# A change to a kernel

A Trainium2 kernel in raw Bass. Each change is traced through the code before it is run; then its result is given, and at the end why.

## The inputs

The reference program's inputs, by name, type and shape:

~~~text
x: float32 [2, 512, 1024]
ctx_4096: float32 [2, 1024, 1024]
L0_attn_Wqkv: float32 [1024, 768]
L0_attn_bqkv: float32 [768]
L0_attn_Wo: float32 [256, 1024]
L0_attn_bo: float32 [1024]
L0_xattn_x1_scale: float32 [1]
L0_xattn_x1_zp: float32 [1]
L0_xattn_x2_scale: float32 [1]
L0_xattn_x2_zp: float32 [1]
L0_ffn_c1_w: float32 [16, 1024]
L0_ffn_c2_w: float32 [3584, 16]
L0_ffn_w1: float32 [3584, 1024]
L0_ffn_w2t: float32 [3584, 1024]
~~~

## The kernel

This version passes the check below. Parts that the changes do not touch are left out, as marked.

~~~python
from contextlib import ExitStack
import concourse.bass as bass
from concourse import mybir
P = 128
F32 = mybir.dt.float32
F32R = mybir.dt.float32r
BF16 = mybir.dt.bfloat16
ALU = mybir.AluOpType
ACT = mybir.ActivationFunctionType
AX = mybir.AxisListType
KB = 1024
BANK = 512
U1_BANK = 4
RING = 6
EPS = 1e-5
WARM = 44
FLOOR = -2.0 ** 120
ROUND = 12582912.0
QMAX = 255.0
# ... lines 20 to 28 stand in the diff
    jobs += [("PT", 1, i) for i in range(4)]
    jobs += both("WO", 0) + both("WO", 1) + both("O", 1)
    for t in range(2, 6):
        jobs += both("WO", t)
    jobs += both("CB", 0) + both("WO", 6) + both("XA", 0) + both("WO", 7) + both("XA", 1) + both("CB", 1)
    for t in range(2, 7):
        jobs += both("XA", t)
    jobs += both("T3", 0) + both("T3", 1) + both("XA", 7)
    for t in range(2, 6):
        jobs += both("T3", t)
    jobs += [("U", 0)] + both("T3", 6) + both("T3", 7)
    return jobs
# ... lines 41 to 53 left out
HI_KINDS = ("T1", "Q", "V", "PT", "O", "T3")
def nth(*job):
    return JOBS.index(job)
def last_in(b):
    return max(n for n in range(NJ) if n % RING == b)
def nth_hi(*job):
# ... lines 60 to 66 stand in the diff
    TB = NT // NB
    KD = D // P
    HD = wqkv.shape[3]
    DC = HD // P
    RANK = c1.shape[2]
    SLOTS = P // RANK
    BLK = 64
    NG = c2.shape[0]
    GH = c2.shape[2]
    GJ = GH // P
    SB = TB * P
    SCALE = 1.0 / 16.0
    assert (D, NT, HD, GH, SB, HD ** 0.5) == (1024, 8, 256, BANK // 2, BANK, 1 / SCALE)
    base = (nc.sbuf_base + 31) // 32 * 32
    def at(name, kb, shape, dt):
        t = nc.alloc_sbuf_tensor_at(name, shape, dt, offset=base + int(kb * KB))
        size = 2 if dt == BF16 else 4
        for d in shape[1:]:
            size *= d
        assert base + int(kb * KB) + size <= nc.sbuf_usable_end, name
        return t
# ... lines 88 to 93 stand in the diff
    q_hi, q_lo, k_hi, k_lo, v_hi, v_lo = (
        [at(f"{n}{b}", 144 + 24 * b + 4 * i, [P, TB, HD] if n[0] == "v" else [P, DC, SB], F32R) for b in range(NB)]
        for i, n in enumerate(("q_hi", "q_lo", "k_hi", "k_lo", "v_hi", "v_lo")))
    xn = at("xn", 192, [P, 2, D], F32)
    ctx_raw = at("ctx_raw", 48, [P, 2, D], F32)
    ctx_slot = [ctx_raw[:, 0, :], ctx_raw[:, 1, :], xn[:, 0, :], xn[:, 1, :]]
    probs = at("probs", 56, [P, TB, SB], F32)
    q2 = [at("q2_0", 32, [P, KD, D], BF16), at("q2_1", 96, [P, KD, D], BF16)]
    pT_hi = at("pT_hi", 64, [P, TB, SB], F32R)
    pT_lo = at("pT_lo", 72, [P, TB, SB], F32R)
    oT_hi = [at(f"oT_hi{b}", kb, [P, DC, SB], F32R) for b, kb in enumerate((80, 56))]
    oT_lo = [at(f"oT_lo{b}", kb, [P, DC, SB], F32R) for b, kb in enumerate((84, 60))]
# ... lines 106 to 117 left out
    H = KD // 2
# ... lines 119 to 139 left out
    bo_b = at("bo_b", 200, [P, D], F32)
# ... lines 141 to 149 left out
    id_f = small("id_f", [P, P], F32)
# ... lines 151 to 159 left out
    rstd = small("rstd", [P, NT], F32)
    nmr = small("nmr", [P, NT], F32)
# ... lines 162 to 176 left out
    with ExitStack() as ctx:
# ... lines 178 to 181 left out
        row_sum = {rnd: score_bank[0][:, (4 + rnd) * NT:(5 + rnd) * NT] for rnd in (1, 2)}
        u_bank = [bank[nth("U", 0) % RING], bank[U1_BANK]]
        c1_wide = c1_raw[:, :, :].rearrange("p k (o r) -> p k o r", o=1)
        q1T_bank = bank[7][:, :].bitcast(BF16)
        def sem(name):
# ... lines 187 to 192 stand in the diff
        Wo_loaded = sem("Wo_loaded")
        c1_loaded = sem("c1_loaded")
        c2_loaded = sem("c2_loaded")
        r_loaded = [sem(f"r_loaded{i}") for i in range(4)]
        w2_loaded = [sem(f"w2_loaded{j}") for j in range(2)]
# ... lines 198 to 203 left out
        mm_done = sem("mm_done")
        hi_done = sem("hi_done")
        bank_free = sem("bank_free")
        vec = sem("vec")
        mv_done = sem("mv_done")
        mean_ready = sem("mean_ready")
        var_done = sem("var_done")
        normed3 = sem("normed3")
        eps_ready = sem("eps_ready")
        root_table = sem("root_table")
# ... lines 214 to 219 stand in the diff
        W_lo_done = sem("W_lo_done")
        bo_added = sem("bo_added")
        nbias_ready = sem("nbias_ready")
        exp_done = sem("exp_done")
        Wo_hi_done = sem("Wo_hi_done")
# ... lines 225 to 261 left out
        unit_done = sem("unit_done")
        unit_added = sem("unit_added")
        def job_bank(*job):
            return bank[nth(*job) % RING]
        def job_pair(kind, a):
# ... lines 267 to 272 stand in the diff
            return t if rnd == 1 else TB + t
        def value_halves(b, i):
            first, second = (bank[7], job_bank("V", b, i)) if (b, i) == (0, 0) else 2 * (job_bank("V", b, i),)
            return first[:, 0:HD], second[:, HD:2 * HD]
        NU = 2 * NT
# ... lines 278 to 312 left out
        def _(sp):
            def load_x(*tiles):
                for t in tiles:
                    sp.dma_start(x[:, t, :], x_in[t]).then_inc(x_loaded[t], 16)
            def load_W(i, *halves):
                for h in halves:
                    k = slice(h * KD // 2, (h + 1) * KD // 2)
                    sp.dma_start(W_raw[:, i, k, :], wqkv[i][:, k, :]).then_inc(W_loaded[i][h], 16)
            load_x(0, 1)
            load_W(W_ORDER[0], 0, 1)
            load_x(2, 3)
            load_W(W_ORDER[1], 0, 1)
            for dst, src in ((bqk_s[:, :], bqk), (bv_b[:, :], bv.partition_broadcast(P)),
                             (bo_b[:, :], bo.partition_broadcast(P))):
                sp.dma_start(dst, src).then_inc(bias_loaded, 16)
# ... lines 328 to 336 stand in the diff
                sp.dma_start(ctx_slot[i % 4], ctx_in[i]).then_inc(ctx_loaded[i % 4], 16)
            def load_r(g, i):
                r, a = divmod(i, 2)
                sp.dma_start(raws[i][:, :, :].rearrange("p k m -> p (k m)"),
                             w1[g * GJ + r][:, a * BANK:(a + 1) * BANK]).then_inc(r_loaded[i], 16)
            def load_w2(g, j):
                sp.dma_start(w2_raw[:, j, :], w2[g * GJ + j]).then_inc(w2_loaded[j], 16)
            def load_c2(g):
                for i in range(SLOTS):
                    sp.dma_start(c2_raw[RANK * i:RANK * (i + 1), :], c2[g]).then_inc(c2_loaded, 16)
            sp.wait_ge(mm_done, nth("V", 1, 1) + 1)
            sp.dma_start(c1_raw[:, :, :], c1).then_inc(c1_loaded, 16)
            sp.wait_ge(mm_done, nth("O", 1, 1) + 1)
# ... lines 350 to 353 left out
            sp.wait_ge(mm_done, nth("CB", 1, 1) + 1)
            load_c2(0)
            sp.wait_ge(c2_done, 1)
            load_c2(1)
            def next_group(g, last):
                sp.wait_ge(hid_done, g * 4 + 4)
                for i in (2, 3, 0, 1):
                    load_r(g + 1, i)
                if not last:
                    sp.wait_ge(c2_done, g + 2)
                    load_c2(g + 2)
                sp.wait_ge(unit_done, g * NU + NU)
# ... lines 366 to 370 left out
            for p in range(1, NU - 2, 2):
                t = tile_order(NG - 1)[p // 2]
                sp.wait_ge(unit_added, (NG - 1) * NU + p + 1)
                sp.dma_start(out[t], x[:, t, :]).then_inc(stored, 16)
            t = tile_order(NG - 1)[NT - 1]
            for n in range(2):
                c = slice(n * BANK, (n + 1) * BANK)
                sp.wait_ge(unit_added, (NG - 1) * NU + NU - 1 + n)
                sp.dma_start(out[t][:, c], x[:, t, c]).then_inc(stored, 16)
            sp.wait_ge(stored, 16 * (NT + 1))
        @block.gpsimd
        def _(pool):
            nc.gpsimd.memset(id_f[:, :], 0.0).then_inc(ident_zeroed, 1)
            pool.wait_ge(ident_zeroed, 1)
            nc.gpsimd.affine_select(out=id_f[:, :], in_=id_f[:, :], compare_op=ALU.not_equal, fill=1.0,
                                    base=0, pattern=[[-1, P]], channel_multiplier=1).then_inc(ident_ready, 1)
            for n, i in enumerate(W_ORDER):
                for h in range(2):
                    if (n, h) == (0, 0):
                        pool.wait_ge(V_hi_done, 1)
                    else:
                        pool.wait_ge(W_hi_done, 2 * n + h)
                    k = slice(h * KD // 2, (h + 1) * KD // 2)
# ... lines 394 to 402 stand in the diff
                        pool.wait_ge(bo_added, NT)
                    pool.wait_ge(q2_done, KD * (b + 1))
                else:
                    pool.wait_ge(summing, b * (KD - 2) + i - 1)
                add = q2_sum[b][:, :].bitcast(F32) if i > 1 else q2[b][:, 0, :]
                nc.gpsimd.tensor_tensor(q2_sum[b][:, :], add, q2[b][:, i, :],
                                        ALU.add).then_inc(q2_summed if i == KD - 1 else summing, 1)
            def cut_Wo():
                pool.wait_ge(Wo_hi_done, 1)
                nc.gpsimd.tensor_tensor(Wo_lo[:, :, :], Wo_raw[:, :, :], Wo_hi[:, :, :].bitcast(F32),
                                        ALU.subtract).then_inc(Wo_lo_done, 1)
            for i in range(NB * KD):
                pool.wait_ge(ctx_rounded, i + 1)
                if i == KD:
                    add_q2(0, 1)
                    add_q2(0, 2)
                    pool.wait_ge(mm_done, nth("Q", 1, 3) + 1)
                nc.gpsimd.tensor_scalar(q2[i // KD][:, i % KD, :], ctx_slot[i % 4], -(ROUND + CENTRE), 1.0,
                                        ALU.add, ALU.mult).then_inc(q2_done, 1)
# ... lines 422 to 427 left out
            add_q2(0, 7)
            pool.wait_ge(c1_hi_done, 1)
            odd = c1_cut[:, :, :, :].rearrange("p k (a s) r -> p k a s r", s=2)[:, :, :, 1, :]
            nc.gpsimd.tensor_tensor(odd, c1_wide.to_broadcast([P, KD, SLOTS // 2, RANK]), odd.bitcast(F32),
                                    ALU.subtract).then_inc(c1_done, 1)
# ... lines 433 to 439 stand in the diff
                pool.wait_ge(rstd_ready, nth_chain(2, t) + 1)
                if t >= 4:
                    pool.wait_ge(mm_done, nth("T3", t - 4, 1) + 1)
                nc.gpsimd.tensor_scalar(xn3[t % 4][:, :], x[:, t, :], rstd[:, t:t + 1], nmr[:, t:t + 1], ALU.mult,
                                        ALU.add).then_inc(normed3, 1)
            def lo_A(g, i, raw, hi, lo):
                pool.wait_ge(A_hi_done, cuts_before(g) + (i + 1))
                nc.gpsimd.tensor_tensor(lo[:, :, :], raw[:, :, :], hi[:, :, :].bitcast(F32), ALU.subtract).then_inc(A_lo_done, 1)
            def lo_w2(g, j):
                pool.wait_ge(w2_hi_done, g * GJ + (j + 1))
                nc.gpsimd.tensor_tensor(w2_lo[:, j, :], w2_raw[:, j, :], w2_hi[:, j, :].bitcast(F32), ALU.subtract).then_inc(w2_lo_done, 1)
# ... lines 451 to 473 left out
            def lo_T(n, half):
                pool.wait_ge(T_hi_done, 2 * (1, 2, 4, 3).index(n) + half + 1)
                k = slice(2 * half, 2 * half + 2)
                nc.gpsimd.tensor_tensor(T_lo[n][:, k, :], T_raw[n][:, k, :], T_hi[n][:, k, :].bitcast(F32),
                                        ALU.subtract).then_inc(T_lo_done, 1)
# ... lines 479 to 536 left out
        def _(act):
            def roots(rnd, t):
# ... lines 539 to 542 left out
                else:
                    act.wait_ge(mv_done, s.stop if rnd == 0 else NT + s.stop - TB)
                nc.scalar.activation(sdev[:, s], var[rnd][:, s] if on_act(rnd, t) else mv[:, s, 1], ACT.Sqrt, bias=eps,
                                     scale=4.0).then_inc(sdev_ready, 1)
            def variance(rnd, t):
# ... lines 548 to 551 left out
                nc.scalar.activation(spread[:, n % 2, :], x[:, t, :], ACT.Square, bias=mean32[rnd][:, t:t + 1],
                                     scale=1.0 / 32.0, accum_out=var[rnd][:, t:t + 1]).then_inc(var_done, 1)
            def norm(rnd, t):
                act.wait_ge(rstd_ready, nth_chain(rnd, t) + 1)
                if rnd == 0 and t >= 2:
                    act.wait_ge(mm_done, nth("T1", t - 2, 1) + 1)
                if rnd == 1 and t < 2:
                    act.wait_ge(q2_done, 2 * KD - 1 + t)
                if rnd == 1 and t >= 2:
                    act.wait_ge(q1_done, t - 1)
                dst = xn[:, t % 2, :]
                mul, add = (qmul, qadd) if rnd == 1 else (rstd, nmr)
                func = ACT.Relu if rnd == 1 else ACT.Identity
                nc.scalar.activation(dst, x[:, t, :], func, bias=add[:, t:t + 1],
                                     scale=mul[:, t:t + 1]).then_inc(normed, 1)
            def hi_T(rnd, t, h):
                job = ("T1" if rnd == 0 else "T3", t, h)
                act.wait_ge(mm_done, nth(*job) + 1)
# ... lines 570 to 575 stand in the diff
                nc.scalar.activation(W_hi[:, i, k, :], W_raw[:, i, k, :], ACT.Copy).then_inc(W_hi_done, 1)
            def hi_Q(b, c):
                act.wait_ge(mm_done, nth("Q", b, c) + 1)
                if b == 0 and c == 0:
                    act.wait_ge(bias_loaded, 48)
# ... lines 581 to 583 left out
                nc.scalar.activation(dst[:, c % DC, :], job_bank("Q", b, c)[:, :], ACT.Identity,
                                     bias=bqk_s[:, c:c + 1], scale=1.0).then_inc(hi_done, 1)
            def hi_V(b, i):
                act.wait_ge(vbias_added, 2 * b + i + 1)
                if (b, i) == (0, 0):
                    for s, pv in enumerate(value_halves(0, 0)):
                        last = nc.scalar.activation(v_hi[0][:, s, :], pv, ACT.Copy)
                    last.then_inc(hi_done, 1)
                    return
                nc.scalar.activation(v_hi[b][:, 2 * i:2 * i + 2, :],
                                     job_bank("V", b, i)[:, :].rearrange("p (t d) -> p t d", t=2),
                                     ACT.Copy).then_inc(hi_done, 1)
            def exp(b, i):
                n = b * TB + i
                act.wait_ge(nbias_ready, n + 1)
                if b == 0 and i == 0:
                    act.wait_ge(mm_done, nth("V", 0, 1) + 1)
                if b == 1:
                    act.wait_ge(mm_done, nth("PT", 0, i) + 1)
                nc.scalar.activation(probs[:, i, :], job_bank("S", b, i)[:, :], ACT.Exp, bias=nbias[:, n:n + 1],
                                     scale=SCALE, accum_out=psum_row[:, n:n + 1]).then_inc(exp_done, 1)
            def hi_PT(b, i):
                act.wait_ge(mm_done, nth("PT", b, i) + 1)
                nc.scalar.activation(pT_hi[:, :, i * P:(i + 1) * P],
                                     job_bank("PT", b, i)[:, :].rearrange("p (k m) -> p k m", k=TB),
                                     ACT.Copy).then_inc(hi_done, 1)
            def hi_O(b, c):
                act.wait_ge(mm_done, nth("O", b, c) + 1)
                nc.scalar.activation(oT_hi[b][:, c, :], job_bank("O", b, c)[:, :], ACT.Copy).then_inc(hi_done, 1)
            def scale_ctx(i):
                act.wait_ge(ctx_loaded[i % 4], 16 * (i // 4 + 1))
                nc.scalar.activation(ctx_slot[i % 4], ctx_slot[i % 4], ACT.Relu, bias=qp[:, 3:4],
                                     scale=inv2).then_inc(ctx_scaled, 1)
            def copy_q1T(t):
                act.wait_ge(q1T_done, t + 1)
                if t >= 2:
                    act.wait_ge(mm_done, nth("XA", t - 2, 1) + 1)
                nc.scalar.activation(q1T[:, t % 2, :, :], q1T_bank.rearrange("p (k m) -> p k m", k=KD),
                                     ACT.Copy).then_inc(q1T_copied, 1)
# ... lines 623 to 632 left out
            def hi_A(g, i, src, slot):
                nc.scalar.activation(slot[:, :, :], src[:, :, :], ACT.Copy).then_inc(A_hi_done, 1)
            def plain_hi(g, i):
                if i == 0:
                    if g == 0:
                        act.wait_ge(mm_done, nth("O", 1, 1) + 1)
# ... lines 639 to 642 left out
            def hi_w2(g, j):
                act.wait_ge(w2_loaded[j], g * 16 + 16)
                if isinstance(g, int) and g == 0:
                    act.wait_ge(mm_done, nth("XA", NT - 1, 1) + 1)
                nc.scalar.activation(w2_hi[:, j, :], w2_raw[:, j, :], ACT.Copy).then_inc(w2_hi_done, 1)
            def hi_T_sum(n, half):
                act.wait_ge(T_summing, {1: 3, 2: 8, 4: 12, 3: 17}[n] + {1: 3, 2: 2, 4: 2, 3: 3}[n] * half)
                k = slice(2 * half, 2 * half + 2)
                nc.scalar.activation(T_hi[n][:, k, :], T_raw[n][:, k, :], ACT.Copy).then_inc(T_hi_done, 1)
            def copy_p1(g):
                act.wait_ge(prod_done, fast(g, 4, 0))
                nc.scalar.activation(p1, bank[0][:, :], ACT.Copy).then_inc(p1_copied, 1)
            def hi_u(b):
                if b == 0:
                    act.wait_ge(mm_done, nth("U", 0) + 1)
                else:
                    act.wait_ge(u1_done, 1)
                nc.scalar.activation(u_stack[:, b * SB:(b + 1) * SB], u_bank[b][:, :], ACT.Copy).then_inc(u_hi_done, 1)
# ... lines 661 to 667 left out
            def both(f, *a):
                f(*a, 0)
                f(*a, 1)
# ... lines 671 to 674 left out
            norm(0, 0)
            norm(0, 1)
            both(hi_T, 0, 0)
            hi_W(W_ORDER[0], 1)
            both(hi_T, 0, 1)
            roots(0, 2)
            hi_W(W_ORDER[1], 0)
            norm(0, 2)
            norm(0, 3)
            both(hi_T, 0, 2)
            hi_W(W_ORDER[1], 1)
# ... lines 686 to 705 stand in the diff
            for i in range(4):
                scale_ctx(i)
            for c in range(4):
                hi_Q(1, c)
                scale_ctx(2 * c + 4)
                scale_ctx(2 * c + 5)
            hi_V(1, 0)
# ... lines 713 to 715 left out
            hi_V(1, 1)
            act.wait_ge(mm_done, nth("V", 1, 1) + 1)
            act.dma_start(Wo_raw[:, :, :], wo).then_inc(Wo_loaded, 16)
# ... lines 719 to 722 left out
            nc.scalar.activation(Wo_hi[:, :, :], Wo_raw[:, :, :], ACT.Copy).then_inc(Wo_hi_done, 1)
# ... lines 724 to 732 left out
            nc.scalar.activation(c1_cut[:, :, :, :], c1_wide.to_broadcast([P, KD, SLOTS, RANK]),
                                 ACT.Copy).then_inc(c1_hi_done, 1)
# ... lines 735 to 832 left out
        def _(dve):
            chained = [0]
            def link(ins, off=0):
                chained[0] += 1
                ins.then_inc(vec, 1)
                dve.wait_ge(vec, chained[0] + off)
            def free(ins):
                ins.then_inc(bank_free, 1)
            def stats_of(t, kind=None):
                for n in range(2):
                    if kind:
                        dve.wait_ge(bank_free, nth(kind, t, n) + 1)
                    ins = nc.vector.bn_stats(stats[:, t, 6 * n:6 * n + 6], x[:, t, n * BANK:(n + 1) * BANK])
                link(ins)
                nc.vector.bn_aggr(mv[:, t, :], stats[:, t, :]).then_inc(mv_done, 1)
            def mean_of(rnd, kind, t):
                dve.wait_ge(bank_free, nth(kind, t, 1) + 1)
                nc.vector.tensor_scalar(mean32[rnd][:, t:t + 1], row_sum[rnd][:, t:t + 1], -1.0 / (32 * D), None,
                                        ALU.mult).then_inc(mean_ready, 1)
            def norm_scale(rnd, t):
# ... lines 853 to 862 left out
                if rnd == 1:
                    nc.vector.tensor_scalar(qmul[:, s], rstd_ps[:, s], inv1, None, ALU.mult)
                    link(nc.vector.scalar_tensor_tensor(nmr_ps[:, s], mean, minus, rstd_ps[:, s], ALU.mult, ALU.mult))
                    nc.vector.tensor_scalar(qadd[:, s], nmr_ps[:, s], inv1, qp[:, 1:2], ALU.mult,
                                            ALU.add).then_inc(rstd_ready, 1)
                else:
                    nc.vector.reciprocal(rstd[:, s], root[:, s])
                    nc.vector.scalar_tensor_tensor(nmr[:, s], mean, minus, rstd_ps[:, s], ALU.mult,
                                                   ALU.mult).then_inc(rstd_ready, 1)
            def lo_T(rnd, t, halves=(0, 1)):
                for h in halves:
                    job = ("T1" if rnd == 0 else "T3", t, h)
                    dve.wait_ge(hi_done, nth_hi(*job) + 1)
                    k, m = slice(4 * h, 4 * h + 4), slice((t % TB) * P, (t % TB + 1) * P)
# ... lines 877 to 882 stand in the diff
                free(nc.vector.scalar_tensor_tensor(
                    lo[b][:, c % DC, :], job_bank("Q", b, c)[:, :], bqk_s[:, c:c + 1],
                    hi[b][:, c % DC, :].bitcast(F32), ALU.add, ALU.subtract))
            def lo_V(b, i):
                dve.wait_ge(mm_done, nth("V", b, i) + 1)
                if (b, i) == (0, 0):
                    for pv in value_halves(0, 0):
                        last = nc.vector.tensor_tensor(pv, pv, bv_b[:, :], ALU.add)
                    last.then_inc(vbias_added, 1)
                    dve.wait_ge(hi_done, nth_hi("V", 0, 0) + 1)
                    for s, pv in enumerate(value_halves(0, 0)):
                        last = nc.vector.tensor_tensor(v_lo[0][:, s, :], pv, v_hi[0][:, s, :].bitcast(F32), ALU.subtract)
                    free(last)
                    return
                pv = job_bank("V", b, i)[:, :].rearrange("p (t d) -> p t d", t=2)
                nc.vector.tensor_tensor(
                    pv, pv, bv_b[:, :].rearrange("p (o d) -> p o d", o=1).to_broadcast([P, 2, HD]),
                    ALU.add).then_inc(vbias_added, 1)
                dve.wait_ge(hi_done, nth_hi("V", b, i) + 1)
                free(nc.vector.tensor_tensor(v_lo[b][:, 2 * i:2 * i + 2, :], pv,
                                             v_hi[b][:, 2 * i:2 * i + 2, :].bitcast(F32), ALU.subtract))
            def maxima(b):
                for i in range(TB):
                    n = b * TB + i
                    dve.wait_ge(mm_done, nth("S", b, i) + 1)
                    link(nc.vector.reduce_max(smax[:, n:n + 1], job_bank("S", b, i)[:, :], AX.X))
                    nc.vector.tensor_scalar(nbias[:, n:n + 1], smax[:, n:n + 1], -SCALE, None,
                                            ALU.mult).then_inc(nbias_ready, 1)
# ... lines 911 to 925 left out
            def add_WO(t):
                dve.wait_ge(bo_added, t + 1)
                dve.wait_ge(mm_done, nth("WO", t, 1) + 1)
                if on_act(1, t):
                    nc.vector.scalar_tensor_tensor(x[:, t, :], job_pair("WO", t), pinv[:, t:t + 1], x[:, t, :], ALU.mult,
                                                   ALU.add, accum_out=row_sum[1][:, t:t + 1]).then_inc(bank_free, 2)
                    mean_of(1, "WO", t)
                else:
                    nc.vector.scalar_tensor_tensor(x[:, t, :], job_pair("WO", t), pinv[:, t:t + 1], x[:, t, :], ALU.mult,
                                                   ALU.add).then_inc(bank_free, 2)
            def round_ctx(i):
                r = ctx_slot[i % 4]
                dve.wait_ge(ctx_scaled, i + 1)
# ... lines 939 to 945 stand in the diff
                    dve.wait_ge(mm_done, nth("CB", b, n) + 1)
                    free(nc.vector.tensor_scalar(corr[:, b, n * BANK:(n + 1) * BANK], job_bank("CB", b, n)[:, :],
                                                 cs, None, ALU.mult))
            def row_biases():
                dve.wait_ge(q1_done, NT)
                nc.vector.tensor_scalar(rowbias[:, :], q1_sum[:, :], rb_mul, rb_add, ALU.mult,
                                        ALU.add).then_inc(rowbias_ready, 1)
            def add_XA(t):
                dve.wait_ge(corr_added, t + 1)
                dve.wait_ge(mm_done, nth("XA", t, 1) + 1)
                nc.vector.scalar_tensor_tensor(x[:, t, :], job_pair("XA", t), s12, x[:, t, :], ALU.mult, ALU.add,
                                               accum_out=row_sum[2][:, t:t + 1]).then_inc(bank_free, 2)
                mean_of(2, "XA", t)
            def lo_u(b):
                dve.wait_ge(u_hi_done, b + 1)
                for q in (1, 3):
                    quarter = slice(32 * q, 32 * q + 32)
                    lo = u_stack[quarter, b * SB:(b + 1) * SB]
                    ins = nc.vector.tensor_tensor(lo, u_bank[b][quarter, :], lo.bitcast(F32), ALU.subtract)
# ... lines 965 to 968 left out
            def cut_c2(g, off=0):
# ... lines 970 to 972 left out
                nc.vector.tensor_tensor(c2_stack[half, :], c2_raw[half, :], c2_stack[half, :].bitcast(F32),
                                        ALU.subtract).then_inc(c2_done, 1)
# ... lines 975 to 988 left out
            def lo_h(g, r, b):
                dve.wait_ge(h_hi_done, g * 4 + (c_order(g).index((r, b)) + 1))
                s = slice(b * SB, (b + 1) * SB)
                nc.vector.scalar_tensor_tensor(h_lo[:, r, s], bank[c_bank(g, r, b)][:, :], 0.0,
                                               h_hi[:, r, s].bitcast(F32), ALU.max, ALU.subtract).then_inc(h_lo_done, 1)
            def add_sum(dst, src, part):
                return nc.vector.tensor_tensor(dst, bank[src][:, :], part, ALU.add).then_inc(sum_done, 1)
# ... lines 996 to 1021 left out
            def add_unit(g, p):
# ... lines 1023 to 1025 left out
                if isinstance(g, int) and g == 0:
# ... lines 1027 to 1029 left out
                    nc.vector.scalar_tensor_tensor(x[:, t, c], bank[unit_banks(g)[p]][:, :], rowbias[:, t:t + 1],
                                                   x[:, t, c], ALU.add, ALU.add).then_inc(unit_added, 1)
                else:
                    nc.vector.tensor_tensor(x[:, t, c], bank[unit_banks(g)[p]][:, :], x[:, t, c],
                                            ALU.add).then_inc(unit_added, 1)
# ... lines 1035 to 1047 left out
            lo_T(0, 0, (0,))
            first_stats(3)
            lo_T(0, 0, (1,))
            norm_scale(0, 2)
            lo_T(0, 1)
            lo_T(0, 2)
            dve.wait_ge(bias_loaded, 48)
# ... lines 1055 to 1070 stand in the diff
            nc.vector.tensor_tensor(s12, qp[:, 0:1], qp[:, 2:3], ALU.mult)
            nc.vector.tensor_scalar(d1, qp[:, 1:2], -1.0, CENTRE, ALU.mult, ALU.add)
            link(nc.vector.tensor_scalar(d2, qp[:, 3:4], -1.0, CENTRE, ALU.mult, ALU.add))
            nc.vector.tensor_tensor(cs, s12, d1, ALU.mult)
            link(nc.vector.tensor_tensor(rb_mul, s12, d2, ALU.mult))
            nc.vector.scalar_tensor_tensor(rb_add, rb_mul, float(D), d1, ALU.mult, ALU.mult).then_inc(qp_ready, 1)
# ... lines 1077 to 1079 left out
            nc.vector.tensor_copy(id_b[:, :], id_f[:, :]).then_inc(id_b_ready, 1)
# ... lines 1081 to 1092 left out
            nc.vector.tensor_scalar(ones_r[:, :], id_f[:, :], 0.0, 1.0, ALU.mult, ALU.add).then_inc(ones_r_ready, 1)
# ... lines 1094 to 1210 left out
        def _(pe):
            def take_bank(*job):
                n = nth(*job)
                if n >= RING:
                    pe.wait_ge(bank_free, n - RING + 1)
            def made(*job):
                pe.wait_ge(bank_free, nth(*job) + 1)
            def split_mm(dst, pairs, between=lambda n: None, open_ended=False):
                for n, ((ah, al), (bh, bl)) in enumerate(pairs):
# ... lines 1220 to 1222 left out
                    last = nc.tensor.matmul(dst, al, bh, start=False, stop=n == len(pairs) - 1 and not open_ended)
                return last
            def transpose_norm(rnd, t):
                if rnd == 2:
                    pe.wait_ge(normed3, t + 1)
                else:
                    pe.wait_ge(normed, t + 1)
                for h in range(2):
                    job = ("T1" if rnd == 0 else "T3", t, h)
                    take_bank(*job)
                    for k in range(4):
                        c = slice((4 * h + k) * P, (4 * h + k + 1) * P)
# ... lines 1235 to 1240 stand in the diff
                for s in range(2):
                    if s == 0:
                        pe.wait_ge(V_hi_done, 1)
                    else:
                        take_bank("V", 0, 0)
                    pe.wait_ge(hi_done, nth_hi("T1", s, 1) + 1)
                    for k in range(KD):
                        if s == 0 and k == KD // 2:
                            pe.wait_ge(W_hi_done, 1)
                        nc.tensor.matmul(out[s], xT_hi[0][:, k, cols[s]], W_hi[:, 2, k, :], start=k == 0, stop=False)
                for h in range(2):
                    pe.wait_ge(W_lo_done, h + 1)
                    for s in range(2):
                        for k in range(h * KD // 2, (h + 1) * KD // 2):
                            nc.tensor.matmul(out[s], xT_hi[0][:, k, cols[s]], W_lo[:, 2, k, :], start=False, stop=False)
                for s in range(2):
                    made("T1", s, 1)
                    for k in range(KD):
                        last = nc.tensor.matmul(out[s], xT_lo[0][:, k, cols[s]], W_hi[:, 2, k, :], start=False,
                                                stop=k == KD - 1)
                    if s == 0:
                        between()
                last.then_inc(mm_done, 1)
            def project_qk(b, c):
                take_bank("Q", b, c)
                if b == 0:
                    pe.wait_ge(W_lo_done, 2 * W_ORDER.index(c // DC) + 2)
                m = slice((c % DC) * P, (c % DC + 1) * P)
                split_mm(job_bank("Q", b, c)[:, :],
                         [((W_hi[:, c // DC, k, m], W_lo[:, c // DC, k, m]), (xT_hi[b][:, k, :], xT_lo[b][:, k, :]))
                          for k in range(KD)]).then_inc(mm_done, 1)
            def project_v(b, i, halfway=lambda: None):
                take_bank("V", b, i)
                def second_half(n):
                    if n == KD // 2:
                        pe.wait_ge(W_lo_done, 2)
                for s in range(2):
# ... lines 1278 to 1283 left out
                    last = split_mm(job_bank("V", b, i)[:, s * HD:(s + 1) * HD],
                                    [((xT_hi[b][:, k, m], xT_lo[b][:, k, m]), (W_hi[:, 2, k, :], W_lo[:, 2, k, :]))
                                     for k in range(KD)], second_half)
                last.then_inc(mm_done, 1)
            def scores(b, i):
# ... lines 1289 to 1292 left out
                split_mm(job_bank("S", b, i)[:, :],
                         [((q_hi[b][:, c, m], q_lo[b][:, c, m]), (k_hi[b][:, c, :], k_lo[b][:, c, :]))
                          for c in range(DC)]).then_inc(mm_done, 1)
            def transpose_probs(b, i):
                take_bank("PT", b, i)
                pe.wait_ge(exp_done, b * TB + i + 1)
                for k in range(TB):
                    last = nc.tensor.transpose(job_bank("PT", b, i)[:, k * P:(k + 1) * P],
                                               probs[:, i, k * P:(k + 1) * P], id_f[:, :])
                last.then_inc(mm_done, 1)
            def mix_values(b, c):
# ... lines 1304 to 1307 left out
                split_mm(job_bank("O", b, c)[:, :],
                         [((v_hi[b][:, k, m], v_lo[b][:, k, m]), (pT_hi[:, k, :], pT_lo[:, k, :]))
                          for k in range(TB)]).then_inc(mm_done, 1)
            def project_out(t):
# ... lines 1312 to 1316 left out
                for n in range(2):
                    take_bank("WO", t, n)
                    c = slice(n * BANK, (n + 1) * BANK)
                    split_mm(job_bank("WO", t, n)[:, :],
                             [((oT_hi[t // TB][:, d, m], oT_lo[t // TB][:, d, m]), (Wo_hi[:, d, c], Wo_lo[:, d, c]))
                              for d in range(DC)]).then_inc(mm_done, 1)
# ... lines 1323 to 1329 left out
            def transpose_q1(t):
# ... lines 1331 to 1333 left out
                for k in range(KD):
                    last = nc.tensor.transpose(q1T_bank[:, k * P:(k + 1) * P], q1[:, t % 4, k * P:(k + 1) * P],
                                               id_b[:, :])
                last.then_inc(q1T_done, 1)
            def quantised_product(t):
# ... lines 1339 to 1343 left out
                for n in range(2):
                    take_bank("XA", t, n)
                    for k in range(KD):
                        last = nc.tensor.matmul(job_bank("XA", t, n)[:, :], q1T[:, t % 2, k, :],
# ... lines 1348 to 1350 left out
            def rank_projection(b, between=lambda n: None):
# ... lines 1352 to 1358 left out
                for k in range(KD):
                    between(k)
                    for part in (xT_hi, xT_lo):
                        last = nc.tensor.matmul(u_bank[b][:, :], c1_cut[:, k].rearrange("p s r -> p (s r)"),
# ... lines 1363 to 1365 left out
            def score_pair(g, n):
# ... lines 1367 to 1378 left out
                for s in range(2):
                    t = 2 * pair_order(g)[n] + s
                    last = nc.tensor.matmul(score_bank[n % 2][:, s * GH:(s + 1) * GH], u_stack[:, t * P:(t + 1) * P],
                                            c2_stack[:, :], start=True, stop=True)
                last.then_inc(score_done, 1)
            def product(dst, hi, lo, B, first, closed=False, between=lambda n: None):
                B_hi, B_lo = B
                for k in range(H):
# ... lines 1387 to 1389 left out
                    last = nc.tensor.matmul(dst, lo[:, k, :], B_hi[:, k, :], start=False, stop=closed and k == H - 1)
                return last
            def hidden_mask(g, r, b, alone=False):
                pe.wait_ge(pick_ready, g * PAIRS + (pair_order(g).index(2 * b + 1) + 1))
                for i in range(TB):
                    last = nc.tensor.matmul(bank[c_bank(g, r, b)][:, i * P:(i + 1) * P],
# ... lines 1396 to 1457 left out
            def outputs(g, last_group=False):
                for p in range(NU):
# ... lines 1460 to 1466 left out
                    for j in range(GJ):
# ... lines 1468 to 1471 left out
                        last = nc.tensor.matmul(dst, h_lo[:, j, m], w2_hi[:, j, c], start=False, stop=j == GJ - 1)
                    last.then_inc(unit_done, 1)
                    if not last_group and p in (1, 4, 9, 13):
                        score_pair(g + 1, (1, 4, 9, 13).index(p))
            pe.wait_ge(ident_ready, 1)
            for i in range(WARM):
                nc.tensor.transpose(bank[7][:, (i % 4) * P:(i % 4 + 1) * P], id_f[:, :], id_f[:, :])
            transpose_norm(0, 0)
# ... lines 1480 to 1497 stand in the diff
            project_v(1, 1)
            for i in range(TB):
                transpose_probs(0, i)
            for i in range(TB):
# ... lines 1502 to 1562 left out
def kernel(x, ctx_4096, L0_attn_Wqkv, L0_attn_bqkv, L0_attn_Wo, L0_attn_bo, L0_xattn_x1_scale, L0_xattn_x1_zp,
# ... lines 1564 to 1568 left out
    wqkv, bqkv = np.asarray(L0_attn_Wqkv), np.asarray(L0_attn_bqkv)
    B, S, D = x.shape
    HD = D // 4
    nt, kd, ni = B * S // P, D // P, L0_ffn_w1.shape[0] // P
    c1, c2, w1, w2 = (np.asarray(a) for a in (L0_ffn_c1_w, L0_ffn_c2_w, L0_ffn_w1, L0_ffn_w2t))
# ... lines 1574 to 1579 stand in the diff
        "bv": bqkv[2 * HD:],
        "wo": np.asarray(L0_attn_Wo).reshape(HD // P, P, D).transpose(1, 0, 2),
        "bo": np.asarray(L0_attn_bo),
        "s1": np.asarray(L0_xattn_x1_scale), "z1": np.asarray(L0_xattn_x1_zp),
        "s2": np.asarray(L0_xattn_x2_scale), "z2": np.asarray(L0_xattn_x2_zp),
        "c1": c1.T.reshape(kd, P, rank).transpose(1, 0, 2),
        "c2": c2.reshape(-1, BANK // 2, rank).transpose(0, 2, 1),
        "w1": w1.reshape(ni, P, kd, P).transpose(0, 3, 2, 1).reshape(ni, P, D),
        "w2": w2.reshape(ni, P, D),
# ... lines 1589 to 1596 left out
~~~

## The check

Each version is built for the chip and then run in the instruction-level simulator with its race detector on. The run must end, and the outputs must be finite and agree with the reference within bounds. A version can fail by a data race, a semaphore race, a deadlock, NaN or inf, wrong values, a read of memory that it has not written, or a refusal by the build. The simulator fills memory that was never written with NaN and refuses most reads of bytes that still belong to an earlier tile.

## Change 1, to the kernel above

~~~diff
--- before.py
+++ after.py
@@ -20,9 +20,8 @@
 CENTRE = 128.0
 def job_order():
     both = lambda kind, a: [(kind, a, 0), (kind, a, 1)]
-    jobs = both("T1", 0) + both("T1", 1) + both("T1", 2) + [("V", 0, 0)] + both("T1", 3) + [("V", 0, 1)]
-    jobs += [("Q", 0, 0), ("Q", 0, 1)] + both("T1", 4) + [("Q", 0, 2)] + both("T1", 5)
-    jobs += [("Q", 0, 3)] + both("T1", 6) + both("T1", 7)
+    jobs = both("T1", 0) + both("T1", 1) + both("T1", 2) + [("V", 0, 0)] + both("T1", 3)
+    jobs += [("Q", 0, 0), ("R", 0), ("Q", 0, 1), ("R", 1), ("Q", 0, 2), ("Q", 0, 3), ("V", 0, 1)]
     jobs += [("S", 0, i) for i in range(4)]
     jobs += [("Q", 1, c) for c in range(4)] + both("V", 1)
     jobs += [("PT", 0, i) for i in range(4)] + [("S", 1, i) for i in range(4)] + both("O", 0)
@@ -60,7 +59,7 @@
     return sum(j[0] in HI_KINDS for j in JOBS[:nth(*job)])
 def nth_chain(rnd, t):
     return next(n for n, (r, first, count) in enumerate(CHAINS) if r == rnd and first <= t < first + count)
-def decoder_layer(nc, x_in, ctx_in, wqkv, bqk, bv, wo, bo, s1, z1, s2, z2, c1, c2, w1, w2, out):
+def decoder_layer(nc, x_in, xT_in, ctx_in, wqkv, bqk, bv, wo, bo, s1, z1, s2, z2, c1, c2, w1, w2, out):
     D = x_in.shape[2]
     NT = x_in.shape[0]
     NB = 2
@@ -88,6 +87,7 @@
     x = at("x", 0, [P, NT, D], F32)
     xT_hi = [at(f"xT_hi{b}", 32 + 32 * b, [P, KD, SB], F32R) for b in range(NB)]
     xT_lo = [at(f"xT_lo{b}", 48 + 32 * b, [P, KD, SB], F32R) for b in range(NB)]
+    xT_raw = at("xT_raw", 80, [P, KD, SB], F32)
     W_hi = at("W_hi", 96, [P, 3, KD, HD], F32R)
     W_lo = at("W_lo", 120, [P, 3, KD, HD], F32R)
     W_raw = at("W_raw", 168, [P, 3, KD, HD], F32)
@@ -187,6 +187,7 @@
             return ctx.enter_context(nc.semaphore(name))
         x_loaded = [sem(f"x_loaded{t}") for t in range(NT)]
         W_loaded = [[sem(f"W_loaded{i}_{h}") for h in range(2)] for i in range(3)]
+        xT_loaded = sem("xT_loaded")
         bias_loaded = sem("bias_loaded")
         qp_loaded = sem("qp_loaded")
         ctx_loaded = [sem(f"ctx_loaded{i}") for i in range(4)]
@@ -214,6 +215,9 @@
         sdev_ready = sem("sdev_ready")
         rstd_ready = sem("rstd_ready")
         normed = sem("normed")
+        xT_normed = sem("xT_normed")
+        xT_hi_done = sem("xT_hi_done")
+        xT_lo_done = sem("xT_lo_done")
         vbias_added = sem("vbias_added")
         W_hi_done = sem("W_hi_done")
         V_hi_done = sem("V_hi_done")
@@ -267,6 +271,8 @@
             n = nth(kind, a, 0) % RING
             assert n % 2 == 0 and nth(kind, a, 1) == nth(kind, a, 0) + 1
             return banks[:, n * BANK:(n + 2) * BANK]
+        def token_pair(p, h):
+            return (slice(None), slice(4 * h, 4 * h + 4), slice(2 * p * P, 2 * (p + 1) * P))
         def on_act(rnd, t):
             return rnd == 2 or rnd == 1 and t < TB
         def nth_var(rnd, t):
@@ -328,9 +334,10 @@
             load_x(4, 5)
             load_W(W_ORDER[2], 0, 1)
             load_x(6, 7)
+            sp.dma_start(xT_raw[:, :, :], xT_in).then_inc(xT_loaded, 16)
             for i, src in enumerate((s1, z1, s2, z2)):
                 sp.dma_start(qp[:, i:i + 1], src.partition_broadcast(P)).then_inc(qp_loaded, 16)
-            sp.wait_ge(mm_done, nth("T1", 7, 1) + 1)
+            sp.wait_ge(mm_done, nth("V", 0, 1) + 1)
             for i in range(NB * KD):
                 if i >= 4:
                     sp.wait_ge(q2_done, i - 3)
@@ -394,9 +401,24 @@
                     nc.gpsimd.tensor_tensor(W_lo[:, i, k, :], W_raw[:, i, k, :], W_hi[:, i, k, :].bitcast(F32),
                                             ALU.subtract).then_inc(W_lo_done, 1)
             pool.wait_ge(bias_loaded, 48)
-            for t in range(NT):
-                pool.wait_ge(normed, t + 1)
-                nc.gpsimd.tensor_tensor(x[:, t, :], x[:, t, :], bo_b[:, :], ALU.add).then_inc(bo_added, 1)
+            def add_bo(*tiles):
+                for t in tiles:
+                    if t < TB:
+                        pool.wait_ge(normed, t + 1)
+                    else:
+                        pool.wait_ge(mv_done, t + 1)
+                    nc.gpsimd.tensor_tensor(x[:, t, :], x[:, t, :], bo_b[:, :], ALU.add).then_inc(bo_added, 1)
+            def lo_xT(p):
+                for h in range(2):
+                    pool.wait_ge(xT_hi_done, 2 * p + h + 1)
+                    at_pair = token_pair(p, h)
+                    nc.gpsimd.tensor_tensor(xT_lo[1][at_pair], xT_raw[at_pair], xT_hi[1][at_pair].bitcast(F32),
+                                            ALU.subtract).then_inc(xT_lo_done, 1)
+            add_bo(0, 1, 2, 3)
+            lo_xT(0)
+            add_bo(4)
+            lo_xT(1)
+            add_bo(5, 6, 7)
             def add_q2(b, i):
                 if i == 1:
                     if b == 0:
@@ -433,7 +455,7 @@
             for i in range(1, KD):
                 add_q2(1, i)
             def add_corr(t):
-                pool.wait_ge(normed, NT + t + 1)
+                pool.wait_ge(normed, TB + t + 1)
                 pool.wait_ge(bank_free, nth("CB", t // TB, 1) + 1)
                 nc.gpsimd.tensor_tensor(x[:, t, :], x[:, t, :], corr[:, t // TB, :], ALU.add).then_inc(corr_added, 1)
             def norm3(t):
@@ -570,6 +592,11 @@
                 nc.scalar.activation(
                     xT_hi[t // TB][:, 4 * h:4 * h + 4, (t % TB) * P:(t % TB + 1) * P],
                     job_bank(*job)[:, :].rearrange("p (k m) -> p k m", k=4), ACT.Copy).then_inc(hi_done, 1)
+            def hi_xT(p):
+                for h in range(2):
+                    act.wait_ge(xT_normed, 2 * p + h + 1)
+                    at_pair = token_pair(p, h)
+                    nc.scalar.activation(xT_hi[1][at_pair], xT_raw[at_pair], ACT.Copy).then_inc(xT_hi_done, 1)
             def hi_W(i, h):
                 act.wait_ge(W_loaded[i][h], 16)
                 k = slice(h * KD // 2, (h + 1) * KD // 2)
@@ -686,20 +713,14 @@
             hi_V(0, 0)
             both(hi_T, 0, 3)
             both(hi_W, W_ORDER[2])
-            hi_V(0, 1)
             roots(0, 4)
-            norm(0, 4)
-            norm(0, 5)
             hi_Q(0, 0)
             hi_Q(0, 1)
-            both(hi_T, 0, 4)
-            norm(0, 6)
+            hi_xT(0)
             hi_Q(0, 2)
-            both(hi_T, 0, 5)
-            norm(0, 7)
+            hi_xT(1)
             hi_Q(0, 3)
-            both(hi_T, 0, 6)
-            both(hi_T, 0, 7)
+            hi_V(0, 1)
             for i in range(TB):
                 exp(0, i)
             act.wait_ge(qp_ready, 1)
@@ -877,6 +898,17 @@
                     free(nc.vector.tensor_tensor(
                         xT_lo[t // TB][:, k, m], job_bank(*job)[:, :].rearrange("p (k m) -> p k m", k=4),
                         xT_hi[t // TB][:, k, m].bitcast(F32), ALU.subtract))
+            def norm_xT(p):
+                dve.wait_ge(mm_done, nth("R", p) + 1)
+                dve.wait_ge(xT_loaded, 16)
+                row = job_bank("R", p)[:, :].rearrange("p (s o m) -> p s o m", s=2, o=1)
+                scale, shift = (row[:, s].to_broadcast([P, 4, 2 * P]) for s in range(2))
+                for h in range(2):
+                    part = xT_raw[token_pair(p, h)]
+                    link(nc.vector.tensor_tensor(part, part, scale, ALU.mult))
+                    last = nc.vector.tensor_tensor(part, part, shift, ALU.add)
+                    last.then_inc(xT_normed, 1)
+                free(last)
             def lo_Q(b, c):
                 dve.wait_ge(hi_done, nth_hi("Q", b, c) + 1)
                 hi, lo = (q_hi, q_lo) if c < DC else (k_hi, k_lo)
@@ -939,7 +971,7 @@
                 nc.vector.tensor_scalar(r, r, QMAX, ROUND, ALU.min, ALU.add).then_inc(ctx_rounded, 1)
             def round_q1(t):
                 r = xn[:, t % 2, :]
-                dve.wait_ge(normed, NT + t + 1)
+                dve.wait_ge(normed, TB + t + 1)
                 nc.vector.tensor_scalar(r, r, QMAX, ROUND, ALU.min, ALU.add).then_inc(q1_rounded, 1)
             def copy_CB(b):
                 for n in range(2):
@@ -1055,16 +1087,14 @@
             lo_V(0, 0)
             lo_T(0, 3)
             first_stats(4, 5, 6, 7)
-            lo_V(0, 1)
             norm_scale(0, 4)
             lo_Q(0, 0)
+            norm_xT(0)
             lo_Q(0, 1)
-            lo_T(0, 4)
+            norm_xT(1)
             lo_Q(0, 2)
-            lo_T(0, 5)
             lo_Q(0, 3)
-            lo_T(0, 6)
-            lo_T(0, 7)
+            lo_V(0, 1)
             dve.wait_ge(qp_loaded, 64)
             nc.vector.reciprocal(inv1, qp[:, 0:1])
             nc.vector.reciprocal(inv2, qp[:, 2:3])
@@ -1235,6 +1265,15 @@
                         src = xn3[t % 4][:, c] if rnd == 2 else xn[:, t % 2, c]
                         last = nc.tensor.transpose(job_bank(*job)[:, k * P:(k + 1) * P], src, id_f[:, :])
                     last.then_inc(mm_done, 1)
+            def spread_rows(p):
+                pe.wait_ge(rstd_ready, nth_chain(0, TB) + 1)
+                take_bank("R", p)
+                for s, rows in enumerate((rstd, nmr)):
+                    for i in range(2):
+                        t, c = TB + 2 * p + i, (2 * s + i) * P
+                        last = nc.tensor.transpose(job_bank("R", p)[:, c:c + P],
+                                                   rows[:, t:t + 1].to_broadcast([P, P]), id_f[:, :])
+                last.then_inc(mm_done, 1)
             def first_values(between):
                 out = value_halves(0, 0)
                 cols = [slice(s * P, (s + 1) * P) for s in range(2)]
@@ -1480,18 +1519,16 @@
             transpose_norm(0, 1)
             first_values(lambda: transpose_norm(0, 2))
             transpose_norm(0, 3)
+            project_qk(0, 0)
+            spread_rows(0)
+            project_qk(0, 1)
+            spread_rows(1)
+            project_qk(0, 2)
+            project_qk(0, 3)
             project_v(0, 1)
-            project_qk(0, 0)
-            project_qk(0, 1)
-            transpose_norm(0, 4)
-            project_qk(0, 2)
-            transpose_norm(0, 5)
-            project_qk(0, 3)
-            transpose_norm(0, 6)
-            transpose_norm(0, 7)
             for i in range(TB):
                 scores(0, i)
-            made("T1", NT - 1, 1)
+            pe.wait_ge(xT_lo_done, 4)
             for c in range(4):
                 project_qk(1, c)
             project_v(1, 0)
@@ -1574,6 +1611,7 @@
     rank = c1.shape[0]
     laid = {
         "x_in": x.reshape(nt, P, D),
+        "xT_in": x[1].T.reshape(kd, P, S).transpose(1, 0, 2),
         "ctx_in": ctx.reshape(B * kd, P, D),
         "wqkv": wqkv.reshape(kd, P, 3, HD).transpose(2, 1, 0, 3),
         "bqk": bqkv[:2 * HD].reshape(2 * HD // P, P).T,
~~~

### Trace

1. Hunks in order.
- `job_order`: T1 jobs for tiles 4 to 7 go; R0 and R1 appear; V(0,1) moves behind Q(0,3).
- Signature and `laid`: new input `xT_in`, the batch-1 transpose of x.
- `xT_raw` at 80 KB, [P, 8, 512] F32.
- Semaphores `xT_loaded`, `xT_normed`, `xT_hi_done`, `xT_lo_done`; helper `token_pair`.
- SP: one more load; the ctx loads wait on V(0,1).
- Pool: `add_bo` waits on `mv_done` for t >= 4; `lo_xT` is new; `add_corr` uses TB.
- ACT: `hi_xT`; norms and hi_T for tiles 4 to 7 go; `hi_V(0,1)` moves last.
- DVE: `norm_xT`; `round_q1` uses TB; `lo_V(0,1)` moves last.
- PE: `spread_rows`; `project_v(0, 1)` moves from before the Q projections to after them; `made("T1", NT - 1, 1)` becomes `xT_lo_done` >= 4.

2. Job numbers. T1 tiles 0 to 2 are 0..5, V(0,0)=6, T1 tile 3 = 7, 8, Q00=9, R0=10, Q01=11, R1=12, Q02=13, Q03=14, V01=15, S(0,·)=16..19, Q(1,·)=20..23. The old prefix had 16+2+4=22 jobs and the new one has 8+2+4+2=16. The difference is 6 = RING, so every later job keeps its bank and the parity assert of `job_pair` holds.

3. Do the shared counters keep job order? PE issues Q00, R0, Q01, R1, Q02, Q03, V01. DVE frees Q00, R0, Q01, R1, Q02, Q03, V01. ACT does hi_Q 0, 1, 2, 3 and then hi_V(0,1), and R is not in HI_KINDS. All three agree with JOBS.

4. Does `xT_raw` clash? It spans 80..96 KB. `xT_lo[1]` is at 48+32=80 KB, the same bytes, so `lo_xT` subtracts in place, element for element. Its reader `hi_xT` has finished, by `pool.wait_ge(xT_hi_done, 2 * p + h + 1)`, and the DVE writer by `act.wait_ge(xT_normed, ...)`. `oT_hi[0]` at 80 KB is written only after the batch-1 projections. No clash among the printed buffers.

5. `norm_xT` operands. `row[:, s]` is [P,1,256] broadcast to [P,4,256]; `part` is [P,4,256]. One input is in PSUM and one in SBUF, which is what the Trainium skill's PSUM page allows VectorE. Multiply to add is a same-engine read after write, and `link` supplies the semaphore wait which the Vector engine page says is needed. For p=1, h=1 the columns are 256..511 and k is 4..7. Correct.

6. `spread_rows`. A [P,1] column broadcast to [P,P] and transposed puts rstd[token] along the free dimension in every partition. c takes 0, 128 for rstd and 256, 384 for nmr, matching `s=2`. `rstd_ready` covers both statistics. R0 takes bank 4 and R1 bank 0, with `bank_free` >= 5 and >= 7. Values and banks agree.

7. `add_bo` for t=4..7 changes x after its bn_stats: `mv_done` >= t+1, and bn_aggr follows a linked bn_stats. No batch-1 norm of round 0 reads x any more. The `normed` count becomes 4 for round 0, so TB+t+1 is right.

8. Region 48..56 KB: `ctx_raw` lies over `xT_lo[0]`. Its last reader is now V01 (job 15), and SP waits for `nth("V", 0, 1) + 1`. `exp(0,0)` writes probs at 56 KB after the same wait. Both hold.

9. Moved block on PE. The old order was `transpose_norm(0, 3)`, `project_v(0, 1)`, `project_qk(0, 0)`. `project_v(0,1)` consumes tiles 2 and 3, so waits for those tiles would stand there; its lines 1278 to 1283 are left out. The new order calls `project_qk(0, 0)` directly after `transpose_norm(0, 3)`. What then orders the reads of `xT_hi[0][:, k, :]` and `xT_lo[0][:, k, :]`, all 512 columns, behind their writers?

10. The waits printed in `project_qk` are `take_bank("Q", 0, 0)`, n=9, hence `bank_free` >= 4, and `W_lo_done` >= 2*index+2. Completion of lo_T for tile 2 needs `bank_free` >= 6 and for tile 3 needs >= 9 (jobs 7 and 8 follow V00).
Earlier PE waits: `take_bank` for T1 jobs 7 and 8 gives 2 and 3; `take_bank("V", 0, 0)`, n=6, gives 1; `made("T1", 1, 1)` gives 4. The largest count known to PE is 4. Nothing there covers tile 2 or 3.

11. Could `W_lo_done` close it? `first_values` uses W index 2 with `W_lo_done` >= 1, 2, so index 2 comes first in `W_ORDER`. If index 0 is second, the bound is 4. Pool's fourth cut depends on `hi_W(W_ORDER[1], 1)`, which ACT issues before `hi_V(0, 0)` and `both(hi_T, 0, 3)`, so even `xT_hi[0]` columns 384..511 are uncovered. If index 0 is third, the bound is 6, which covers ACT's writes but not DVE's `lo_T(0, 3)`. Pool waits for no DVE `lo_T` in that loop. DVE also has `lo_V(0, 0)` before `lo_T(0, 3)`.

12. Could `normed` >= 4 in `transpose_norm(0, 3)` close it? `norm(0, 3)` is issued on ACT before hi_T of tile 2, and it waits only for `mm_done` of T1 tile 1. It proves no lo_T of tile 2 or 3. Lines 1220 to 1222 of `split_mm` are left out, but it is a generic routine fed only APs and a default `between`, and the call passes none. The caller lines between the two calls are printed whole and hold no wait.

13. So the first matmuls of Q00 read `xT_lo[0]` columns 384..511 (and 256..383) while DVE's `lo_T(0, 3)` (and `lo_T(0, 2)`) may still write them. For c=1, `take_bank` n=11 asks `bank_free` >= 6, still short of 9 for tile 3. In between, `spread_rows(0)` waits on `rstd_ready` from `norm_scale(0, 4)`, issued after `lo_T(0, 3)`, so later projections are held back, but Q00 is not.

14. Batch 1 on PE: `xT_lo_done` >= 4 implies every hi, through Pool's waits. No cycle appears: DVE reaches `norm_scale(0, 4)` without any Q job, and ACT reaches `roots(0, 4)` likewise.

15. Weighing. The new path is consistent in values, banks and counts. The fault is the lost wait when `project_v(0, 1)` moved behind `project_qk(0, 0)`: two engines touch the same SBUF bytes with no ordering on any schedule. If timing lets PE run early it also reads unwritten NaN bytes, but the unordered pair exists either way. The forecast is a data race on `xT_lo[0]`, possibly `xT_hi[0]`, in batch 0's first Q projection.

Verdict before the run: it fails with a data race (chance of passing: 7 in 100).

### Result

The version was refused by the build.

~~~text
AssertionError: I-1207: 2 semaphore updates (xT_normed, bank_free) on one instruction; bass accepts 1. The compiler would reject bank_free. Put bank_free on a later instruction.
  line 853, in decoder_layer: @block.vector
  line 1092, in _: norm_xT(0)
  line 911, in norm_xT: free(last)
  line 861, in free: ins.then_inc(bank_free, 1)
~~~

## Trying a fix

The message names `xT_normed` and `bank_free` on one instruction, where one update is allowed. In `norm_xT`, each half's final add gets `last.then_inc(xT_normed, 1)`. After the loop `last` is still the add of h=1, and `free(last)` gives it the second update. The change's new `norm_xT` set this off. A repair needs one update per add while ACT learns of both halves and job R keeps its place in `bank_free`. The second half's add can carry only `bank_free`: its count `nth("R", p) + 1` proves that half to ACT, so no further instruction is needed. `xT_normed` then counts one per pair, p + 1. Separately, steps 10 to 13 hold: Q00 lacks a wait for tiles 2 and 3. `made("T1", 3, 1)`, a count of 9, supplies it before `project_qk(0, 0)`.

~~~diff
--- before.py
+++ after.py
@@ -595,5 +595,8 @@
             def hi_xT(p):
                 for h in range(2):
-                    act.wait_ge(xT_normed, 2 * p + h + 1)
+                    if h == 0:
+                        act.wait_ge(xT_normed, p + 1)
+                    else:
+                        act.wait_ge(bank_free, nth("R", p) + 1)
                     at_pair = token_pair(p, h)
                     nc.scalar.activation(xT_hi[1][at_pair], xT_raw[at_pair], ACT.Copy).then_inc(xT_hi_done, 1)
@@ -908,5 +911,6 @@
                     link(nc.vector.tensor_tensor(part, part, scale, ALU.mult))
                     last = nc.vector.tensor_tensor(part, part, shift, ALU.add)
-                    last.then_inc(xT_normed, 1)
+                    if h == 0:
+                        last.then_inc(xT_normed, 1)
                 free(last)
             def lo_Q(b, c):
@@ -1520,4 +1524,5 @@
             first_values(lambda: transpose_norm(0, 2))
             transpose_norm(0, 3)
+            made("T1", 3, 1)
             project_qk(0, 0)
             spread_rows(0)
~~~

Each add now carries one update. ACT waits for 11 and 13 on `bank_free`, which DVE reaches after adds that need no later ACT work. The count of 9 needs only `lo_T(0, 3)` and earlier frees, none behind a Q job, so no cycle arises; it also covers both `xT_hi[0]` and `xT_lo[0]`. The PE block had not yet been built when the refusal came, so a left-out use of a removed T1 job or an old count remains the main risk. Chance of passing: 80 in 100.

The patched version passed the check.

The patched version passed, so the refusal is gone and the added order makes no cycle; it was not run on a chip. The patch cures the fault for the check and gives up no part of the change: `hi_xT` still starts each half after its own add. `made("T1", 3, 1)` was not tested alone, and the flat claim that Q00 lacks a wait rests on left-out lines such as 1220 to 1222.

## Why change 1 failed

The deciding rule is that one compute instruction, such as this VectorE add, carries one semaphore update; it comes from the builder's message. Before the change no `norm_xT` existed, and DVE's `lo_T` gave each instruction only the update of `free`. The second rule is that a read by one engine needs a wait that covers the other engine's write. Before the change `project_v(0, 1)`, which consumes tiles 2 and 3, stood before the Q projections and likely held that wait.

On a chip. The build refuses this version, so no program exists and nothing reaches a chip.

The trace in hindsight. The forecast of a failure was right, but it named another fault than the one that stopped the version: the build refused it before any race could be looked for. Step 5 closed `norm_xT` with "Correct" after checking shapes, memories and the `link`, but did not count the updates on each instruction. Step 3 counted R0 and R1 as freed without asking which instruction carries that increment. In `lo_V` the printed code puts `vbias_added` and `bank_free` on different instructions. That pattern hinted at the limit, though the rule itself comes from the message.

The race of steps 9 to 13 is likely a real second fault, since the largest printed `bank_free` count that PE knew was 4 and `lo_T(0, 3)` needs 9. Step 12 is wrong that `norm(0, 3)` waits only for `mm_done`, since it also waits for `rstd_ready`; that wait proves nothing on DVE after `norm_scale(0, 2)`, which stands before `lo_T(0, 2)`, so the step's conclusion is unchanged. No run shows the race: the first version was never simulated, and the patched version already holds `made("T1", 3, 1)`, a wait for exactly 9.

To carry over. When a change adds or moves a semaphore update, expand helpers such as `free` and `link` and count the semaphore updates on each compute instruction, the last trip of a loop included, because bass accepts one there.
